# A change to a kernel

A Trainium2 kernel in raw Bass. Each change is traced through the code before it is run; then its result is given, and at the end why.

## The inputs

From the reference program:

~~~python
kernel_name = 'mk_conv_seq_d2_conv_nhwc256_r2_77eefb'
~~~

The reference program's inputs, by name, type and shape:

~~~text
x: float32 [2, 128, 128, 128]
L0_conv_n1_g: float32 [128]
L0_conv_n1_b: float32 [128]
L0_conv_n2_g: float32 [128]
L0_conv_n2_b: float32 [128]
L0_conv_w1: float32 [2, 8, 16, 16]
L0_conv_b1: float32 [2, 8, 16]
L0_conv_w2: float32 [2, 8, 16, 16]
L0_conv_b2: float32 [2, 8, 16]
L0_conv_mw1: float32 [128, 512]
L0_conv_mb1: float32 [512]
L0_conv_mw2: float32 [512, 128]
L0_conv_mb2: float32 [128]
L1_conv_n1_g: float32 [128]
L1_conv_n1_b: float32 [128]
L1_conv_n2_g: float32 [128]
L1_conv_n2_b: float32 [128]
L1_conv_w1: float32 [2, 8, 16, 16]
L1_conv_b1: float32 [2, 8, 16]
L1_conv_w2: float32 [2, 8, 16, 16]
L1_conv_b2: float32 [2, 8, 16]
L1_conv_mw1: float32 [128, 512]
L1_conv_mb1: float32 [512]
L1_conv_mw2: float32 [512, 128]
L1_conv_mb2: float32 [128]
~~~

## The kernel

This version passes the check below. Parts that the changes do not touch are left out, as marked.

~~~python
from contextlib import ExitStack
import numpy as np
import concourse.bass as bass
from concourse import mybir
F32 = mybir.dt.float32
F32R = mybir.dt.float32r
I32 = mybir.dt.int32
ALU = mybir.AluOpType
ACT = mybir.ActivationFunctionType
P = 128
IMAGES, LAYERS = 2, 2
H = W = C = 128
HALF = C // 2
BLOCK = 16
BLOCKS = HALF // BLOCK
LATENT = 4 * C
CHUNKS = LATENT // P
KWS = W // 2
ROWS = 4
TILES = H // ROWS
TOK = ROWS * W
GROUP = 4
CGROUPS = C // GROUP
BATCHES = KWS // GROUP
UNITS = 2 * BATCHES + 2
LN_EPS = 1e-5
LAM = 0.01
DC = float(np.sqrt(H * W))
# ... lines 29 to 34 stand in the diff
PRO_POOL = (2, 4, 4, 4, 1)
PRO_ACT = (2, 4, 4, 4, 1)
CONSTS = 7 * P + 2 * BLOCKS
EVEN = KWS + 1
PB = 8
R_DVE = 20
PARTS = 12
EARLY = 13
SOON = 24
V_DVE = SOON // 2 + 2
V_ACT = CGROUPS - V_DVE
R_POOL0 = TILES - R_DVE
ROW0_BATCH = 2
Z_DVE0 = TILES - sum(PRO_ACT) - sum(PRO_POOL)
SPEC_IN = 16 * 4
RAW_IN = MLP_IN = 16 * 2
X_CREDIT = 2
def row_of():
    h = np.arange(P)
    h[:HALF], h[HALF] = np.arange(1, HALF + 1), 0
    return h
def dft_constants():
    n = np.arange(P, dtype=np.float64)
    h = row_of().astype(np.float64)
    turn = 2 * np.pi / P
    scale = 1 / np.sqrt(P)
    k = np.arange(EVEN, dtype=np.float64)
    cos = np.cos(turn * np.outer(n, k)) * scale
    sin = np.sin(turn * np.outer(n, k)) * scale
    fw = np.stack([cos[:, :KWS], -sin[:, :KWS]], 2)
    fw[:, 0, 1] = cos[:, KWS]
    fh = np.concatenate([np.cos(turn * np.outer(h, k)), np.sin(turn * np.outer(h, k[1:-1]))], 1) * scale
    k_of = np.concatenate([k, -k[1:-1]])
    ih = np.concatenate([np.cos(turn * np.outer(k_of, h[:HALF + 1])),
                         np.sin(turn * np.outer(k_of, -h[HALF + 1:]))], 1) * scale
# ... lines 70 to 78 left out
class Chain:
    def __init__(self, eng, sem):
        self.eng, self.sem, self.base, self.trip, self.n = eng, sem, 0, None, 0
    def add(self, ins):
        ins.then_inc(self.sem, 1)
        self.n += 1
    def settle(self):
        at = self.base + self.n
        self.eng.wait_ge(self.sem, at if self.trip is None else self.trip * self.per + at)
# ... lines 88 to 92 left out
def afno(nc, x, consts, params, out):
    ctx = ExitStack()
    with ctx:
        top = [(nc.sbuf_base + 63) // 64 * 64]
        def at(name, shape, offset, dtype=F32):
            return nc.alloc_sbuf_tensor_at(name, shape, dtype, offset=offset)
        def size(shape):
            return int(np.prod(shape[1:])) * 4
        def sb(name, shape, dtype=F32):
            offset = top[0]
            top[0] = (offset + size(shape) + 31) // 32 * 32
            return at(name, shape, offset, dtype)
# ... lines 105 to 107 left out
        first = sb("first", [P, H, C])
# ... lines 109 to 111 left out
        for i in range(2):
            arena_at[i] = top[0]
            arena[i] = sb(f"arena{i}", [P, H, C])
# ... lines 115 to 119 left out
            return paired[s % 2]
        def spec_of(s):
            return spectra[(s + 1) % 2]
        def y_of(s):
            return columns_of[s % 2]
        def v_of(s):
            return paired[(s + 1) % 2]
        def resid_of(s):
            return arena[s % 2]
        cst = sb("cst", [P, CONSTS])
        FW, FH, IH, DE, DO, IDENT, REVERSE = (cst[:, i * P:(i + 1) * P] for i in range(7))
        mask = cst[:, 7 * P:].rearrange("p (s b) -> p s b", s=2)
        w1s = sb("w1s", [P, 2, 2, 2, HALF])
        w2s = sb("w2s", [P, 2, 2, HALF])
        wraw = sb("wraw", [P, 2, 2, 2, BLOCK])
        vectors = sb("vectors", [P, 4, 2])
        gain64, beta64, b1v, dcbias = (vectors[:, i, :] for i in range(4))
        b2rep = sb("b2rep", [P, 2, 2, HALF])
        b2cols = sb("b2cols", [P, 2, HALF, 2])
        betarow = sb("betarow", [P, C])
        gain1 = sb("gain1", [P, C])
# ... lines 141 to 148 stand in the diff
        xout = sb("xout", [P, 2, ROWS, C])
        assert top[0] <= nc.sbuf_usable_end, (top[0], nc.sbuf_usable_end)
        mw1raw = at("mw1raw", [P, LATENT], xout_at + size([P, ROWS, C]))
        o = work_at
        gsb = at("gsb", [P, 2, GROUP, P], o); o += size(gsb.shape)
        usb = at("usb", [P, 2, GROUP, P], o); o += size(usb.shape)
        osb = at("osb", [P, 2, GROUP, P], o); o += size(osb.shape)
        vsb = at("vsb", [P, 2, HALF, GROUP, 2], o); o += size(vsb.shape)
        csb = at("csb", [P, 2, HALF, GROUP, 2], o); o += size(csb.shape)
        nyq = at("nyq", [P, 2, P], o); o += size(nyq.shape)
        yedge = at("yedge", [P, 2, 2, HALF, 2], o); o += size(yedge.shape)
        tedge = at("tedge", [P, 2, 2, C], o); o += size(tedge.shape)
        assert o <= work_at + EARLY * size([P, ROWS, C])
        o = work_at
        xnext = at("xnext", [P, 4, ROWS, C], o); o += size(xnext.shape)
        gz = at("gz", [P, 4, ROWS, C], o); o += size(gz.shape)
        hn = at("hn", [P, 2, ROWS, C], o); o += size(hn.shape)
        hth = at("hth", [P, 2, TOK], o, F32R); o += size(hth.shape)
        htl = at("htl", [P, 2, TOK], o, F32R); o += size(htl.shape)
        gel = at("gel", [P, 2, CHUNKS, TOK], o); o += size(gel.shape)
        mw1h = at("mw1h", [P, LATENT], o, F32R); o += size(mw1h.shape)
# ... lines 170 to 176 stand in the diff
        prs = at("prs", [P, TILES * ROWS], o); o += size(prs.shape)
        pnm = at("pnm", [P, TILES * ROWS], o); o += size(pnm.shape)
        pva = at("pva", [P, PB * ROWS], o); o += size(pva.shape)
        pn0 = at("pn0", [P, PB * ROWS], o); o += size(pn0.shape)
        ps = ctx.enter_context(nc.psum_tensor("ps", [P, 8, 512], F32))
        between = nc.dram_tensor("between", [IMAGES, H, W, C], F32).ap()
        aside = nc.dram_tensor("aside", [IMAGES, TILES, W, ROWS, C], F32).ap()
        cst_in, mask_in = sem("cst_in"), sem("mask_in")
        x_in = [sem(f"x_in{b}") for b in range(len(BATCH))]
        spec_in, gain_in, raw_in, mlp_in = sem("spec_in"), sem("gain_in"), sem("raw_in"), sem("mlp_in")
        spec_built, dc_mm, spec_done = sem("spec_built"), sem("dc_mm"), sem("spec_done")
        st_pro, z_dve, z_act, z_pool, gz_done, r_done, r_dve = (
            sem(n) for n in ("st_pro", "z_dve", "z_act", "z_pool", "gz_done", "r_done", "r_dve"))
        s1_mm, a_act, a_dve = (sem(n) for n in ("s1_mm", "a_act", "a_dve"))
        s2_mm, m1_mm, m2_mm = sem("s2_mm"), sem("m1_mm"), sem("m2_mm")
        g_out, e_out, u_out, o_out, v_out, y_done = (
            sem(n) for n in ("g_out", "e_out", "u_out", "o_out", "v_out", "y_done"))
        t_edge, x_mm = sem("t_edge"), sem("x_mm")
        ih_mm, v_act, v_dve = sem("ih_mm"), sem("v_act"), sem("v_dve")
        mlp_w, mlp_b_mm, mlp_b = sem("mlp_w"), sem("mlp_b_mm"), sem("mlp_b")
        iw_mm, h2_done, rs_done = sem("iw_mm"), sem("h2_done"), sem("rs_done")
        iw_soon = sem("iw_soon")
        hn_done, t_mm, hi_out, lo_out = sem("hn_done"), sem("t_mm"), sem("hi_out"), sem("lo_out")
        f1_mm, gelu_out, f2_mm, x_out, mb2_done, z_new = (
            sem("f1_mm"), sem("gelu_out"), sem("f2_mm"), sem("x_out"), sem("mb2_done"), sem("z_new"))
        xn_in = [sem(f"xn_in{i}") for i in range(4)]
# ... lines 203 to 213 left out
        def rows(dram, h0, n):
            return dram[bass.ds(h0, n), :, :].rearrange("h w c -> w h c")
        def transfers(sp, dram, tile, j, r, done, row0, store):
            last = isinstance(j, int) and 4 * j + r == TILES - 1
            h0 = tile_of(j, r) * ROWS + (1 if r % 2 == 0 or last else 0)
            whole = [(rows(dram, h0, ROWS - last), tile[:, 1:] if last else tile, done)]
            if last:
                whole.append((rows(dram, 0, 1), tile[:, 0:1], row0))
            for far, near, signal in whole:
                sp.dma_start(far if store else near, near if store else far).then_inc(signal, 16)
        block = ctx.enter_context(nc.Block())
        def inverse_std(dve, chain, m2, v, y, t):
            chain.add(dve.tensor_scalar(v, m2, -0.5 / C, -0.5 * LN_EPS, ALU.mult, ALU.add))
            chain.settle()
            chain.add(dve.tensor_scalar(y.bitcast(I32), v.bitcast(I32), -0.5, MAGIC, ALU.mult, ALU.add))
            for _ in range(3):
                chain.settle()
                chain.add(dve.tensor_tensor(t, y, y, ALU.mult))
                chain.settle()
                chain.add(dve.tensor_tensor(t, t, v, ALU.mult))
                chain.settle()
                chain.add(dve.scalar_tensor_tensor(y, t, 1.5, y, ALU.add, ALU.mult))
            chain.settle()
        def spectrum_of(n):
            return n if isinstance(n, int) and n < 2 else n - 2
# ... lines 239 to 243 left out
        def pairs(row):
            return row.rearrange("p (t e) -> p t e", e=2)
        def zrow(s, h):
            return rows_of(s)[:, :, bass.ds(h, 1), :].rearrange("p t h e -> p t (h e)")
# ... lines 248 to 250 left out
        def ztile(s, h0):
            return rows_of(s)[:, :, bass.ds(h0, ROWS), :].rearrange("p t h e -> p h t e")
        def gains(g):
            return pairs(g).unsqueeze(1).to_broadcast([P, ROWS, C // 2, 2])
# ... lines 255 to 258 left out
        def _(sp):
# ... lines 260 to 303 left out
            for s, (layer, _) in enumerate(STEPS):
                last = s == len(STEPS) - 1
# ... lines 306 to 317 left out
                if not last and STEPS[s + 1][0] != layer:
                    load_gain(layer + 1)
                    load_spectral(layer + 1)
                def load(j, r):
                    sp.wait_ge(r_done, R_POOL0 + TILES * s + 4 * j + r - 3)
                    transfers(sp, source[s + 1], xnext[:, r], j, r, xn_in[r], row0_in, False)
# ... lines 324 to 326 left out
                if not last:
# ... lines 328 to 333 left out
                if not last:
                    with sp.Fori(1, TILES // 4 - 1) as j:
# ... lines 336 to 347 left out
                else:
                    with sp.Fori(0, TILES // 4 - 1) as j:
# ... lines 350 to 353 left out
            for i in range(2):
                sp.wait_ge(x_st[i], 16 * (TILES // 2) * len(STEPS))
            sp.wait_ge(row0_st, 16 * len(STEPS))
        @block.tensor
        def _(pe):
# ... lines 359 to 373 left out
            def dft_w(s):
                if s:
                    pe.wait_ge(z_new, TILES * s)
# ... lines 377 to 464 left out
            def first_pair(s, a, b):
# ... lines 466 to 470 left out
                for bank, m, h0 in ((6, DE, 0), (7, DO, H - ROWS)):
                    dst = ps[:, bank - (2 if a else 0), 0:ROWS * GROUP * (b - a)]
                    mm = pe.matmul(dst, m, v_of(s)[:, t, h0:h0 + ROWS, :], start=True, stop=True)
# ... lines 474 to 494 left out
            def idft_w(s, p):
# ... lines 496 to 499 left out
                if isinstance(p, int) and p == PAIRS - 1:
# ... lines 501 to 506 left out
            def turn(s, n, r):
                pe.wait_ge(hn_done, TILES * s + n + 1)
                if not (isinstance(n, int) and n < 2):
                    pe.wait_ge(lo_out, TILES * s + n - 1)
                for i in range(ROWS):
                    mm = pe.transpose(ps[:, 4 + r % 2, P * i:P * i + P], hn[:, r % 2, i, :], IDENT)
                mm.then_inc(t_mm, 1)
            def fc1(s, n, r, m):
                if m == 0:
                    pe.wait_ge(lo_out, TILES * s + n + 1)
                if not (isinstance(n, int) and n == 0 and m < 2):
# ... lines 518 to 522 left out
                pe.matmul(bank, l, hth[:, r % 2, :], start=False, stop=True).then_inc(f1_mm, 1)
            def fc2(s, n, r, m):
                pe.wait_ge(gelu_out, CHUNKS * TILES * s + CHUNKS * n + m + 1)
                if m == 0:
                    pe.wait_ge(x_out, X_CREDIT + TILES * s + n - 1)
                for i in range(ROWS):
                    mm = pe.matmul(ps[:, r % 2, P * i:P * i + P], gel[:, r % 2, m, P * i:P * i + P], mw2[:, m, :],
                                   start=(m == 0 and i == 0), stop=(m == CHUNKS - 1), skip_group_check=True)
                if m == CHUNKS - 1:
                    mm.then_inc(f2_mm, 1)
            def keep_warm(n):
                for _ in range(n):
                    pe.matmul(ps[:, 2, 0:P], IDENT, FH, start=True, stop=True)
            def mlp(s):
                turned(s, SOON + 3)
                first_pair(s, SOON, CGROUPS)
                mlp_bias(s)
                idft_w(s, 1)
                keep_warm(14)
                turn(s, 0, 0)
                keep_warm(5)
# ... lines 544 to 552 stand in the diff
                    known = n if isinstance(j, int) else 4
                    for m in range(CHUNKS):
                        if known + 1 < TILES:
                            fc1(s, n + 1, r + 1, m)
                        fc2(s, n, r, m)
                        if m == 0 and r % 2 == 0 and known + 4 < TILES:
                            idft_w(s, 2 * j + r // 2 + 2)
                        if m == 1 and known + 2 < TILES:
                            turn(s, n + 2, r + 2)
                with pe.Fori(0, TILES // 4 - 2) as j:
                    for r in range(4):
                        tile(j, r)
                for n in range(TILES - 8, TILES):
                    tile(n // 4, n % 4)
            pe.wait_ge(cst_in, 16)
            for s in range(len(STEPS)):
                if s == 0:
                    dc_bias(0)
                dft_w(s)
                if s and s % IMAGES == 0:
                    dc_bias(s // IMAGES)
                filter_(s)
# ... lines 575 to 577 left out
        def _(act):
# ... lines 579 to 581 left out
            def g_copy(s, n, q, first=False):
                act.wait_ge(s2_mm, 2 * BATCHES * s + spectrum_of(n) + 1)
                if first:
                    act.copy(nyq[HALF:P, q], ps[HALF:P, q, 0:P])
                else:
                    act.wait_ge(m1_mm, UNITS * s + n - 1)
                act.copy(gsb[:, q].rearrange("p j k -> p (j k)"), ps[:, q]).then_inc(g_out, 1)
            def e_copy(s, n, q, kws=GROUP):
                act.wait_ge(m1_mm, UNITS * s + n + 1)
                src = ps[:, 2 + q].rearrange("p (j k) -> p j k", j=GROUP)
                act.copy(usb[:, q, 0:kws, 0:EVEN], src[:, 0:kws, 0:EVEN]).then_inc(e_out, 1)
            def o_relu(s, n, q, kws=GROUP, first=False):
                act.wait_ge(u_out, UNITS * s + n + 1)
                if not first:
                    act.wait_ge(m2_mm, UNITS * s + n - 1)
                dst = osb[:, q, 0:kws, :].rearrange("p j k -> p (j k)")
                src = usb[:, q, 0:kws, :].rearrange("p j k -> p (j k)")
                act.activation(dst, src, ACT.Relu, bias=b1v[:, q:q + 1]).then_inc(o_out, 1)
            def v_out_(s, cg, r):
                act.wait_ge(ih_mm, CGROUPS * s + cg + 1)
                evict_v(act.copy, s, cg, r).then_inc(v_act, 1)
# ... lines 603 to 609 stand in the diff
                    row = resid_of(s)[:, bass.ds(ROWS * n + i, 1), :].rearrange("p h c -> p (h c)")
                    ins = act.activation(hn[:, r % 2, i, :], row, ACT.Identity,
                                         bias=shift[:, r // 2, r % 2 * ROWS + i:r % 2 * ROWS + i + 1],
                                         scale=rstd[:, r // 2, r % 2 * ROWS + i:r % 2 * ROWS + i + 1])
                if part:
                    ins.then_inc(hn_done, 1)
            def hi(s, n, r):
                act.wait_ge(t_mm, TILES * s + n + 1)
                act.copy(hth[:, r % 2, :], ps[:, 4 + r % 2]).then_inc(hi_out, 1)
            def gelu(s, n, r, m):
                act.wait_ge(f1_mm, CHUNKS * TILES * s + CHUNKS * n + m + 1)
                if m == 0 and not (isinstance(n, int) and n < 2):
                    act.wait_ge(f2_mm, TILES * s + n - 1)
                act.activation(gel[:, r % 2, m, :], ps[:, 2 + m % 2], ACT.Gelu, bias=mb1f[:, m:m + 1]).then_inc(
                    gelu_out, 1)
            act.dma_start(cst[:, CONSTS - 2 * BLOCKS:], consts[:, CONSTS - 2 * BLOCKS:]).then_inc(mask_in, 16)
            act.dma_start(cst[:, :CONSTS - 2 * BLOCKS], consts[:, :CONSTS - 2 * BLOCKS]).then_inc(cst_in, 16)
            for b in range(len(BATCH)):
                act.wait_ge(st_pro, b + 1)
                for t in range(sum(BATCH[:b + 1]) - PRO_ACT[b], sum(BATCH[:b + 1])):
                    for i in range(ROWS):
                        h = t * ROWS + i
                        ins = act.activation(zrow(0, h), pairs(first[:, h, :]), ACT.Identity,
                                             bias=pnm[:, h:h + 1], scale=prs[:, h:h + 1])
                    ins.then_inc(z_act, 1)
            for s in range(len(STEPS)):
                if s:
                    act.wait_ge(x_out, X_CREDIT + TILES * s)
                for q in range(2):
                    with act.Fori(0, CGROUPS // 8) as j:
# ... lines 640 to 658 left out
                def batch(b, last=False):
                    n = 2 * b + 2
                    g_copy(s, n + 1, 1)
                    e_copy(s, n, 0)
                    o_relu(s, n, 0)
                    if not last:
                        g_copy(s, n + 2, 0)
                    e_copy(s, n + 1, 1)
                    o_relu(s, n + 1, 1)
                with act.Fori(1, BATCHES - 1) as b:
                    batch(b)
                batch(BATCHES - 1, last=True)
                act.wait_ge(y_done, (UNITS + 1) * (s + 1))
                with act.Fori(0, SOON // 4) as j:
                    for r in (0, 2):
                        v_out_(s, 4 * j + r, r)
                for cg in (SOON, SOON + 2, *range(SOON + 4, CGROUPS)):
                    v_out_(s, cg, cg % 4)
                for n in range(2):
                    for part in range(2):
                        normal(s, 0, n, part)
                    if n == 0:
# ... lines 681 to 687 stand in the diff
                    n = 4 * j + r
                    known = n if isinstance(j, int) else 4
                    for m in range(CHUNKS):
                        if m == 2 and known + 2 < TILES:
                            hi(s, n + 2, (r + 2) % 4)
                        if known + 1 < TILES:
                            gelu(s, n + 1, (r + 1) % 4, m)
                        if m == 0 and known + 2 < TILES:
                            normal(s, j + (r + 2) // 4, (r + 2) % 4, 1)
# ... lines 697 to 705 stand in the diff
                    tile(TILES // 4 - 1, r)
        @block.vector
        def _(dve):
            own = Chain(dve, dve_own)
            def build_spectral(n):
                dve.wait_ge(spec_in, SPEC_IN * (n + 1))
                for part in range(PARTS):
                    build_part(part)
                build_done()
            def build_part(part):
                dst, raw = ((w1s[:, 0], wraw[:, 0]), (w1s[:, 1], wraw[:, 0]), (w2s[:, :], wraw[:, 1]))[part // 4]
                re, im = slice(0, HALF), slice(HALF, P)
                half, col, j, sign = (
                    ((re, 0, 0, 0), (re, 1, 1, 0), (im, 0, 1, 1), (im, 1, 0, 0)),
                    ((re, 0, 1, 0), (re, 1, 0, 1), (im, 0, 0, 0), (im, 1, 1, 0)),
                    ((re, 0, 0, 0), (re, 1, 1, 0), (im, 0, 1, 1), (im, 1, 0, 0)))[part // 4][part % 4]
                for q in range(2):
                    src = raw[half, j, q, :].unsqueeze(1).to_broadcast([HALF, BLOCKS, BLOCK])
                    m = mask[half, sign, :].unsqueeze(2).to_broadcast([HALF, BLOCKS, BLOCK])
                    to = dst[half, q, col, :].rearrange("p (b o) -> p b o", b=BLOCKS)
                    own.add(dve.tensor_tensor(to, src, m, ALU.mult))
            def build_done():
                own.add(dve.tensor_copy(b2cols[:, :, :, :], b2rep[:, :, :, :].rearrange("p q r c -> p q c r")))
                own.settle()
                dve.nop().then_inc(spec_built, 1)
            def scale_spectral(n):
                dve.wait_ge(dc_mm, n + 1)
                own.add(dve.tensor_scalar(dcbias[:, :], ps[:, 7, 0:2], DC, None, ALU.mult))
                own.add(dve.tensor_scalar(betarow[0:1, :], betarow[0:1, :], DC, None, ALU.mult))
                for q in range(2):
                    for kind in range(2):
                        t = w1s[:, kind, q].rearrange("p r c -> p (r c)")
                        own.add(dve.tensor_scalar(t, t, gain64[:, q:q + 1], None, ALU.mult))
                own.settle()
                dve.nop().then_inc(spec_done, 1)
            def bn(buf, row, to):
                for i in range(ROWS - 2, -1, -2):
                    src = buf[:, bass.ds(row + i, 2), :].rearrange("p h c -> p c h")
                    ins = dve.bn_stats(to[:, i:i + 2, :].rearrange("p h k -> p (h k)"), src)
                return ins
            dve.wait_ge(mask_in, 16)
            dve.nop().then_inc(x_out, X_CREDIT)
            for b in range(len(BATCH)):
# ... lines 749 to 753 left out
                for t in range(t0, t0 + BATCH[b]):
                    h = ROWS * t
                    own.add(bn(first, h, pst[:, h:h + ROWS, :]))
                own.settle()
                n = ROWS * BATCH[b]
                inverse_std(dve, own, pst[:, own_rows, 2], pva[:, 0:n], prs[:, own_rows], pn0[:, 0:n])
                dve.scalar_tensor_tensor(pnm[:, own_rows], pst[:, own_rows, 1], -1.0, prs[:, own_rows],
                                         ALU.mult, ALU.mult).then_inc(st_pro, 1)
# ... lines 762 to 765 left out
                for t in range(t0 + PRO_POOL[b], t0 + BATCH[b] - PRO_ACT[b]):
                    for i in range(ROWS):
                        h = ROWS * t + i
                        ins = dve.tensor_scalar(zrow(0, h), pairs(first[:, h, :]), pst[:, h, 1:2], prs[:, h:h + 1],
                                                ALU.subtract, ALU.mult)
                    ins.then_inc(z_dve, 1)
# ... lines 772 to 774 left out
            def residual(t):
                if t == R_POOL0:
                    dve.wait_ge(gain_in, 16)
                    own.add(dve.tensor_copy(ps[:, 7, C:2 * C], gain1[:, :]))
# ... lines 779 to 781 left out
                    own.settle()
# ... lines 783 to 786 left out
                own.add(dve.tensor_tensor(by_row(tmp), ztile(0, ROWS * t), gains(ps[:, 7, C:2 * C]), ALU.mult))
                own.settle()
                dve.tensor_tensor(first[:, h, :], first[:, h, :], tmp, ALU.add).then_inc(r_dve, 1)
            def combine(s, n, q, kws=GROUP):
# ... lines 791 to 793 left out
                ops = (ALU.add, ALU.subtract) if kws > 1 else (ALU.subtract, ALU.add)
                dve.tensor_tensor(u[:, :, EVEN:], u[:, :, 1:KWS], odd, ops[1])
                ins = dve.tensor_tensor(u[:, :, 1:KWS], u[:, :, 1:KWS], odd, ops[0])
                ins.then_inc(u_out, 1)
            def shrink(s, n, b, q, kws=GROUP):
# ... lines 799 to 802 left out
                dve.tensor_tensor(v, src, bias, ALU.add).then_inc(v_out, 1)
                dve.wait_ge(v_out, UNITS * s + n + 1)
                own.add(dve.tensor_scalar(cl, v, -LAM, LAM, ALU.max, ALU.min))
                own.settle()
                if kws == 1 or isinstance(b, int) and b == 0:
                    edge = yedge[:, 0 if kws > 1 else 1, :, :, q].rearrange("p r c -> p c r")
                    ins = dve.tensor_tensor(edge, v[:, :, 0], cl[:, :, 0], ALU.subtract)
                    if kws == 1:
                        ins.then_inc(y_done, 1)
                        return
                    own.add(ins)
# ... lines 814 to 818 left out
            def edges(s):
                dve.wait_ge(y_done, (UNITS + 1) * s + 4)
                own.settle()
                shift = yedge[0:1, 0, 0].rearrange("p c q -> p q c")
                own.add(dve.tensor_tensor(shift, shift, betarow[0:1, :].rearrange("p (q c) -> p q c", q=2), ALU.add))
                own.settle()
                for i, op in enumerate((ALU.add, ALU.subtract)):
                    ins = dve.tensor_tensor(tedge[:, i], yedge[:, :, 0].rearrange("p k c q -> p k (c q)"),
                                            yedge[:, :, 1].rearrange("p k c q -> p k (c q)"), op)
                ins.then_inc(t_edge, 1)
            def edges_out(s):
# ... lines 830 to 832 left out
                for r in range(2):
                    ins = dve.tensor_scalar(dst[:, r], src[:, r], 0.5, None, ALU.mult)
                ins.then_inc(y_done, 1)
# ... lines 836 to 838 left out
            def split_weights(s):
                dve.wait_ge(raw_in, RAW_IN * (s + 1))
                own.add(dve.tensor_scalar(mw1h[:, :], mw1raw[:, :], gain2[:, 0:1], None, ALU.mult))
                own.settle()
                dve.scalar_tensor_tensor(mw1l[:, :], mw1raw[:, :], gain2[:, 0:1], mw1h[:, :].bitcast(F32),
                                         ALU.mult, ALU.subtract).then_inc(mlp_w, 1)
            def shift_bias(s):
                dve.wait_ge(mlp_b_mm, s + 1)
                dve.tensor_tensor(mb1f[:, :], ps[:, 0, 0:CHUNKS], mb1[:, :], ALU.add).then_inc(mlp_b, 1)
# ... lines 848 to 853 left out
            def h2_evens(s, a, b):
                top, low, even, _ = first_sums(s, a, b)
                own.add(dve.tensor_tensor(top, even, top, ALU.add))
                own.add(dve.tensor_tensor(low, even[:, ::-1], low, ALU.add))
            def h2_odds(s, a, b):
                top, low, _, odd = first_sums(s, a, b)
                own.add(dve.tensor_tensor(top, odd[:, ::-1], top, ALU.add))
                own.add(dve.tensor_tensor(low, low, odd, ALU.subtract))
            def h2(s, i, h):
                dve.wait_ge(iw_mm, PAIRS * s + 2 * i + h + 1)
                last = isinstance(i, int) and 2 * i + h == PAIRS - 1
# ... lines 865 to 867 left out
                own.add(dve.tensor_tensor(top, even, top, ALU.add))
                if last:
                    dve.tensor_tensor(low[:, 0:1], odd[:, 0:1], low[:, 0:1], ALU.add)
                    own.add(dve.tensor_tensor(low[:, 1:], even[:, 2::-1], low[:, 1:], ALU.add))
                    own.settle()
                    dve.tensor_tensor(top[:, 0:3], odd[:, :0:-1], top[:, 0:3], ALU.add)
                    ins = dve.tensor_tensor(low[:, 1:], low[:, 1:], odd[:, 1:], ALU.subtract)
                else:
                    own.add(dve.tensor_tensor(low, even[:, ::-1], low, ALU.add))
                    own.settle()
                    dve.tensor_tensor(top, odd[:, ::-1], top, ALU.add)
                    ins = dve.tensor_tensor(low, low, odd, ALU.subtract)
                ins.then_inc(h2_done, 2)
            def lower(s, n, r):
                dve.wait_ge(hi_out, TILES * s + n + 1)
                dve.tensor_tensor(htl[:, r % 2, :], ps[:, 4 + r % 2], hth[:, r % 2, :].bitcast(F32),
                                  ALU.subtract).then_inc(lo_out, 1)
            def x_new(s, i, r):
                n = 4 * i + r
                known = n if isinstance(i, int) else 4
                dve.wait_ge(f2_mm, TILES * s + n + 1)
                dve.wait_ge(mb2_done, TILES * s + n + 1)
                if not (s == 0 and known < 2):
                    dve.wait_ge(x_st[r % 2], 16 * (TILES // 2 * s) + (n - r % 2) * 8)
                if s and known == 1:
                    dve.wait_ge(row0_st, 16 * s)
                t = resid_of(s)[:, bass.ds(ROWS * n, ROWS), :].rearrange("p h c -> p (h c)")
                dve.tensor_tensor(xout[:, r % 2].rearrange("p h c -> p (h c)"), ps[:, r % 2], t, ALU.add).then_inc(
                    x_out, 1)
            def last_tile(s):
# ... lines 898 to 901 left out
                dve.tensor_tensor(xout[:, 1].rearrange("p h c -> p (h c)"), ps[:, 1], t, ALU.add).then_inc(x_out, 1)
            for s in range(len(STEPS)):
                last = s == len(STEPS) - 1
# ... lines 905 to 909 left out
                elif s % IMAGES:
                    for q in range(2):
                        with dve.Fori(0, CGROUPS // 8) as j:
# ... lines 913 to 933 left out
                def batch(b, last=False):
                    for q in range(2):
                        if not (last and q):
                            combine(s, 2 * b + 3 + q, 1 - q)
                        shrink(s, 2 * b + 2 + q, b, q)
                batch(1)
                edges_out(s)
                with dve.Fori(2, BATCHES - 1) as b:
                    own.enter(b, 2, 2)
                    batch(b)
                own.leave(BATCHES - 1)
                batch(BATCHES - 1, last=True)
                dve.wait_ge(y_done, (UNITS + 1) * (s + 1))
                with dve.Fori(0, SOON // 4) as j:
                    for r in (1, 3):
                        v_out_(s, 4 * j + r, r)
                split_weights(s)
                dve.wait_ge(resid_in[0], RESID_IN[0] * (s + 1))
                v_out_(s, SOON + 1, 1)
                dve.wait_ge(iw_soon, s + 1)
                h2_evens(s, 0, SOON)
                v_out_(s, SOON + 3, 3)
                own.settle()
                h2_odds(s, 0, SOON)
                own.settle()
                def pair(i, h):
# ... lines 960 to 966 stand in the diff
                        if known:
                            h2(s, i, h)
                        else:
                            dve.wait_ge(iw_mm, PAIRS * s + 1)
                            h2_evens(s, SOON, CGROUPS)
                            own.settle()
                            h2_odds(s, SOON, CGROUPS)
                            own.settle()
# ... lines 975 to 995 stand in the diff
                        a, b = 0 if main else 2 * ROWS, 4 * ROWS if nxt else 2 * ROWS
# ... lines 997 to 1014 stand in the diff
                    for h in range(2):
                        pair(i, h)
                own.leave(PAIRS // 2 - 1)
                for q in range(PAIRS - 2, PAIRS + LAG):
                    pair(q // 2, q % 2)
                last_tile(s)
        @block.gpsimd
        def _(pool):
            def scale(s, h0, tmp):
                pool.tensor_tensor(by_row(tmp), ztile(s, h0), gains(gain1[:, :]), ALU.mult).then_inc(gz_done, 1)
            def residual(to, xtile, tmp):
                pool.tensor_tensor(to, xtile, tmp, ALU.add).then_inc(r_done, 1)
            for b in range(len(BATCH)):
                pool.wait_ge(st_pro, b + 1)
                for t in range(sum(BATCH[:b]), sum(BATCH[:b]) + PRO_POOL[b]):
                    for i in range(ROWS):
                        h = t * ROWS + i
                        ins = pool.tensor_scalar(zrow(0, h), pairs(first[:, h, :]), prs[:, h:h + 1], pnm[:, h:h + 1],
                                                 ALU.mult, ALU.add)
                    ins.then_inc(z_pool, 1)
            pool.wait_ge(gain_in, 16)
            pool.wait_ge(z_pool, sum(PRO_POOL))
            pool.wait_ge(z_act, sum(PRO_ACT))
            pool.wait_ge(z_dve, Z_DVE0)
            for t in range(R_POOL0):
                if t >= 2:
                    pool.wait_ge(r_done, t - 1)
                h = slice(ROWS * t, ROWS * t + ROWS)
                scale(0, ROWS * t, xout[:, t % 2])
                pool.wait_ge(gz_done, t + 1)
                residual(first[:, h, :], first[:, h, :], xout[:, t % 2])
            for s in range(len(STEPS)):
                last = s == len(STEPS) - 1
                if not last and STEPS[s + 1][0] != STEPS[s][0]:
# ... lines 1049 to 1059 stand in the diff
                    b = mb2rep[:, :].unsqueeze(1).to_broadcast([P, ROWS, C])
                    pool.tensor_tensor(t, t, b, ALU.add).then_inc(mb2_done, 1)
                def ready(j, r):
                    pool.wait_ge(rs_done, RS * s + 2 * (j + 1) + r // 2 + 1)
                def scaled(j, r):
                    m = 4 * j + r
                    pool.wait_ge(z_new, TILES * s + m + 1)
                    if s or m >= 4:
                        pool.wait_ge(gz_st[r], 16 * (TILES // 4 * s + j))
                    scale(s + 1, ROWS * tile_of(j, r), gz[:, r])
                def added(j, r):
                    pool.wait_ge(gz_done, R_POOL0 + TILES * s + 4 * j + r + 1)
                    residual(gz[:, r], xnext[:, r], gz[:, r])
# ... lines 1073 to 1104 stand in the diff
    import numpy as _np
    import concourse.bacc as _bacc
    from concourse import mybir as _mybir
    from concourse.bass_utils import run_bass_kernel_spmd as _run
    nc = _bacc.Bacc("TRN2", target_bir_lowering=False, num_devices=1)
    arrays = {}
    def given(name, a):
        a = _np.ascontiguousarray(a)
        arrays[f"in_{name}_dram"] = a
        return nc.dram_tensor(f"in_{name}_dram", a.shape, _mybir.dt.from_np(a.dtype), kind="ExternalInput").ap()
    def laid_out(layer):
        p = {n: _np.asarray(inputs[f"L{layer}_conv_{n}"]) for n in _PARAMS}
        def twice(a):
            return _np.concatenate([a, a], 0)
        def by_row(w):
            return w.reshape(2, 2, HALF, BLOCK).transpose(2, 0, 1, 3)
        b1 = p["b1"].reshape(2, 2, HALF).transpose(0, 2, 1).reshape(P, 2)
        return {
            "blocks": twice(_np.stack([by_row(p["w1"]), by_row(p["w2"])], 1)),
            "vectors": _np.stack([twice(p["n1_g"].reshape(2, HALF).T), twice(p["n1_b"].reshape(2, HALF).T), b1], 1),
            "b2": p["b2"].reshape(2, 2, HALF).transpose(1, 0, 2),
# ... lines 1126 to 1139 left out
~~~

## The check

Each version is built for the chip and then run in the instruction-level simulator with its race detector on. The run must end, and the outputs must be finite and agree with the reference within bounds. A version can fail by a data race, a semaphore race, a deadlock, NaN or inf, wrong values, a read of memory that it has not written, or a refusal by the build. The simulator fills memory that was never written with NaN and refuses most reads of bytes that still belong to an earlier tile.

## Change 1, to the kernel above

~~~diff
--- before.py
+++ after.py
@@ -29,6 +29,7 @@
 MAGIC = float(0x5F3759DF - 2 ** 22 - 2 ** 30)
 STEPS = [(layer, image) for layer in range(LAYERS) for image in range(IMAGES)]
 LAG = 2
+NEAR = 3
 PAIRS = TILES // 2
 RS = PAIRS + LAG
 BATCH = (4, 8, 8, 8, 4)
@@ -141,8 +142,8 @@
         columns = sb("columns", [P, 2 + CHUNKS])
         gain2, beta2, mb1 = columns[:, 0:1], columns[:, 1:2], columns[:, 2:]
         mb1f = sb("mb1f", [P, CHUNKS])
-        stats = sb("stats", [P, 2, 4 * ROWS, 3])
-        rstd = sb("rstd", [P, 2, 4 * ROWS])
+        stats = sb("stats", [P, 3, 4 * ROWS, 3])
+        rstd = sb("rstd", [P, 3, 4 * ROWS])
         var = sb("var", [P, 4 * ROWS])
         nt0 = sb("nt0", [P, 4 * ROWS])
         xout_at = top[0]
@@ -170,7 +171,7 @@
         mw1l = at("mw1l", [P, LATENT], o, F32R); o += size(mw1l.shape)
         mw2 = at("mw2", [P, CHUNKS, C], o); o += size(mw2.shape)
         mb2rep = at("mb2rep", [P, C], o); o += size(mb2rep.shape)
-        shift = at("shift", [P, 2, 4 * ROWS], o); o += size(shift.shape)
+        shift = at("shift", [P, 3, 4 * ROWS], o); o += size(shift.shape)
         assert o <= work_end
         o = arena_at[1]
         pst = at("pst", [P, TILES * ROWS, 3], o); o += size(pst.shape)
@@ -544,9 +545,10 @@
                 pe.wait_ge(mlp_w, s + 1)
                 for m in range(CHUNKS):
                     fc1(s, 0, 0, m)
+                    if m == 0:
+                        turn(s, 1, 1)
                     if m == 1:
                         pe.wait_ge(mlp_b, s + 1)
-                        turn(s, 1, 1)
                 pe.wait_ge(mlp_in, MLP_IN * (s + 1))
                 def tile(j, r):
                     n = 4 * j + r
@@ -603,7 +605,8 @@
             def normal(s, j, r, part):
                 n = 4 * j + r
                 if part == 0:
-                    act.wait_ge(rs_done, RS * s + 2 * j + r // 2 + 1)
+                    late = not isinstance(j, int) or n // 2 > NEAR
+                    act.wait_ge(rs_done, RS * s + 2 * j + r // 2 + 1 + late)
                     if not (isinstance(j, int) and n < 2):
                         act.wait_ge(t_mm, TILES * s + n - 1)
                 for i in (2 * part, 2 * part + 1):
@@ -681,7 +684,7 @@
                         hi(s, 0, 0)
                 act.wait_ge(mlp_b, s + 1)
                 for m in range(CHUNKS):
-                    if m == 2:
+                    if m == 1:
                         hi(s, 1, 1)
                     gelu(s, 0, 0, m)
                 def tile(j, r):
@@ -697,9 +700,9 @@
                         if m == 3 and known + 3 < TILES:
                             normal(s, j + (r + 3) // 4, (r + 3) % 4, 0)
                 normal(s, 0, 2, 0)
-                for r in range(4):
-                    tile(0, r)
-                with act.Fori(1, TILES // 4 - 1) as j:
+                for n in range(8):
+                    tile(n // 4, n % 4)
+                with act.Fori(2, TILES // 4 - 1) as j:
                     for r in range(4):
                         tile(j, r)
                 for r in range(4):
@@ -960,7 +963,8 @@
                     q = 2 * i + h
                     known = q if isinstance(i, int) else 4
                     main = known < PAIRS
-                    nxt = not last and known >= LAG
+                    nxt = not last and LAG <= known <= PAIRS
+                    near = known > NEAR
                     if main:
                         if known >= 2:
                             dve.wait_ge(hn_done, TILES * s + 2 * q - 2)
@@ -975,21 +979,24 @@
                             dve.nop().then_inc(h2_done, 2)
                     if 1 <= known <= PAIRS:
                         lower(s, 2 * q - 2, (2 * h - 2) % 4)
-                    if 3 <= known <= PAIRS or last and known > PAIRS:
+                    if known >= 3:
                         x_new(s, i + (2 * h - 5) // 4, (2 * h - 5) % 4)
                     if main:
                         dve.wait_ge(h2_done, TILES * s + 2 * q + 2)
                         for e in range(2):
                             ins = bn(resid_of(s), (4 * i + 2 * h + e) * ROWS, stats[:, h, e * ROWS:(e + 1) * ROWS, :])
-                    if nxt and known >= 4:
-                        dve.wait_ge(z_new, TILES * s + 2 * q - 6)
+                    if nxt and near:
+                        dve.wait_ge(z_new, TILES * s + 2 * q - 4)
                     if nxt:
                         for e in range(2):
-                            dve.wait_ge(xn_in[2 * h + e], 16 * (TILES // 4 * s + i))
-                            if isinstance(i, int) and 2 * (q - LAG) + e == TILES - 1:
+                            r = 2 * (1 - h if near else h) + e
+                            dve.wait_ge(xn_in[r], 16 * (TILES // 4 * s + i + (h if near else 0)))
+                            if isinstance(i, int) and 2 * (q - 1) + e == TILES - 1:
                                 dve.wait_ge(row0_in, 16 * (s + 2))
                             rows_ = slice((2 + e) * ROWS, (3 + e) * ROWS)
-                            ins = bn(xnext[:, 2 * h + e], 0, stats[:, h, rows_, :])
+                            ins = bn(xnext[:, r], 0, stats[:, h, rows_, :])
+                    if known == 1:
+                        lower(s, 1, 1)
                     if main or nxt:
                         own.add(ins)
                         own.settle()
@@ -997,18 +1004,30 @@
                         inverse_std(dve, own, stats[:, h, a:b, 2], var[:, a:b], rstd[:, h, a:b], nt0[:, a:b])
                         dve.scalar_tensor_tensor(shift[:, h, a:b], stats[:, h, a:b, 1], -1.0, rstd[:, h, a:b],
                                                  ALU.mult, ALU.mult).then_inc(rs_done, 1)
-                    if 1 <= known <= PAIRS:
+                    if 1 < known <= PAIRS:
                         lower(s, 2 * q - 1, (2 * h - 1) % 4)
-                    if known > PAIRS and not last:
-                        x_new(s, i + (2 * h - 5) // 4, (2 * h - 5) % 4)
                     if known >= 2:
                         x_new(s, i + (2 * h - 4) // 4, 2 * h)
+                def nearer():
+                    for e in range(2):
+                        dve.wait_ge(xn_in[e], 16 * (TILES // 4 * s + 2))
+                        ins = bn(xnext[:, e], 0, stats[:, 2, (2 + e) * ROWS:(3 + e) * ROWS, :])
+                    own.add(ins)
+                    own.settle()
+                    a, b = 2 * ROWS, 4 * ROWS
+                    inverse_std(dve, own, stats[:, 2, a:b, 2], var[:, a:b], rstd[:, 2, a:b], nt0[:, a:b])
+                    dve.scalar_tensor_tensor(shift[:, 2, a:b], stats[:, 2, a:b, 1], -1.0, rstd[:, 2, a:b],
+                                             ALU.mult, ALU.mult).then_inc(rs_done, 1)
                 pair(0, 0)
                 shift_bias(s)
                 pair(0, 1)
                 dve.wait_ge(resid_in[1], RESID_IN[1] * (s + 1))
                 pair(1, 0)
                 pair(1, 1)
+                if not last:
+                    nearer()
+                else:
+                    dve.nop().then_inc(rs_done, 1)
                 dve.wait_ge(resid_in[2], RESID_IN[2] * (s + 1))
                 with dve.Fori(2, PAIRS // 2 - 1) as i:
                     own.enter(i, 2 * 14, 2)
@@ -1049,11 +1068,13 @@
                     pool.wait_ge(gain_in, 16 * 2)
                 pool.wait_ge(mlp_in, MLP_IN * (s + 1))
                 def z_rows(j, r):
+                    p = 2 * j + r // 2
+                    h = p % 2 if p < 2 else 2 if p == 2 else (p + 1) % 2
                     h0 = ROWS * tile_of(j, r)
                     for k in range(ROWS):
                         row = (2 + r % 2) * ROWS + k
-                        ins = pool.tensor_scalar(zrow(s + 1, h0 + k), pairs(xnext[:, r, k, :]), rstd[:, r // 2, row:row + 1],
-                                                 shift[:, r // 2, row:row + 1], ALU.mult, ALU.add)
+                        ins = pool.tensor_scalar(zrow(s + 1, h0 + k), pairs(xnext[:, r, k, :]), rstd[:, h, row:row + 1],
+                                                 shift[:, h, row:row + 1], ALU.mult, ALU.add)
                     ins.then_inc(z_new, 1)
                 def bias(s, j, r):
                     t = resid_of(s)[:, bass.ds(ROWS * (4 * j + r), ROWS), :]
@@ -1073,32 +1094,28 @@
                 def biased(n):
                     pool.wait_ge(hn_done, TILES * s + n + 1)
                     bias(s, n // 4, n % 4)
-                for n in range(TILES):
-                    j, r = n // 4 - 1, n % 4
-                    if j >= 0 and not last:
-                        ready(j, r)
-                        z_rows(j, r)
-                        scaled(j, r)
-                    if n >= 2:
-                        biased(n - 2)
-                    if j >= 0 and not last:
-                        added(j, r)
+                if last:
+                    for n in range(TILES):
+                        biased(n)
+                    continue
                 j = TILES // 4 - 1
-                if not last:
-                    ready(j, 0)
-                    z_rows(j, 0)
-                    z_rows(j, 1)
-                for n in (TILES - 2, TILES - 1):
+                for n in range(TILES - 4):
+                    ready(n // 4, n % 4)
+                    z_rows(n // 4, n % 4)
+                    scaled(n // 4, n % 4)
                     biased(n)
-                if not last:
-                    ready(j, 2)
-                    z_rows(j, 2)
-                    z_rows(j, 3)
-                    scaled(j, 0)
-                    for r in range(4):
-                        if r < 3:
-                            scaled(j, r + 1)
-                        added(j, r)
+                    added(n // 4, n % 4)
+                for r in (0, 2):
+                    ready(j, r)
+                    z_rows(j, r)
+                    z_rows(j, r + 1)
+                    biased(4 * j + r)
+                    biased(4 * j + r + 1)
+                scaled(j, 0)
+                for r in range(4):
+                    if r < 3:
+                        scaled(j, r + 1)
+                    added(j, r)
     return nc
 _PARAMS = ["n1_g", "n1_b", "n2_g", "n2_b", "w1", "b1", "w2", "b2", "mw1", "mb1", "mw2", "mb2"]
 def kernel(**inputs):
~~~

### Trace

1. Hunks in order.
- Constants: `NEAR = 3`.
- SBUF: `stats`, `rstd`, `shift` grow from 2 to 3 slots.
- PE: `turn(s, 1, 1)` moves from m == 1, after the `mlp_b` wait, to m == 0.
- ACT `normal`: the `rs_done` wait gains `late`. `hi(s, 1, 1)` moves from m == 2 to m == 1. Eight tiles are peeled instead of four.
- DVE `pair`: `nxt` becomes `LAG <= known <= PAIRS`; `near` is added; `x_new`, the `z_new` wait, the xn slot, and `lower(s, 1, 1)` move. `nearer()` is added after pair 3, or a nop on `rs_done` when last.
- Pool: `z_rows` picks slot h, and the tile loop is rebuilt.

2. Counts of `rs_done`. RS = PAIRS + LAG = 18 per step. When not last: main pairs are q = 0..15, nxt is q = 2..16. Each pair with `main or nxt` gives one increment, so q = 0..16 gives 17, and `nearer` adds one: 18. When last: q = 0..15 gives 16, plus the nop 17; no step follows. The base RS*s holds.

3. Which pair normalises which next-tile pair (p, tiles 2p and 2p+1)? q = 2, 3 (not near): r = 2h+e, wait count i = 1, so p = 0, 1. `nearer`: e = 0, 1, count TILES/4*s + 2, so p = 2 (tiles 8, 9). q = 4 (near, h = 0, i = 2): r = 2+e, count 2, so tiles 4, 5, 6, 7 in j = 0, 1: slots 2, 3 filled twice means j = 1, tiles 6, 7, p = 3. Slots 0, 1 at count 2 are j = 1, tiles 4, 5, p = 2. Correction to `nearer`: tiles 4, 5, p = 2. For q = 2, i = 1, count 1: tiles 0, 1; q = 3: tiles 2, 3. q = 5 (h = 1, i = 2): r = e, count 3, tiles 8, 9, p = 4. So p = q - 1 for q >= 4; q = 16 gives p = 15. `2 * (q - 1) + e == TILES - 1` at q = 16, e = 1 selects the last tile. Coverage is complete, p = 0..15.

4. Pool's slot: p < 2 uses p % 2, matching q = 2, 3 (h = 0, 1). p = 2 uses slot 2. p >= 3 uses (p + 1) % 2 = q % 2 = h. Rows (2 + r % 2)*ROWS match (2 + e)*ROWS. Agreement. j is a Python int there (`n // 4`), so the conditional is legal.

5. `ready(j, r)`: value 2(j+1) + r//2 + 1 = p + 3. p = 0 needs 3: increments q = 0, 1, 2 give 3. p = 1 needs 4 (q = 3). p = 2 needs 5 (`nearer`). p = 3 needs 6 (q = 4). p = 15 needs 18 (q = 16). All exact, and rs_done comes from DVE instructions alone in one queue. The increment is on the `shift` write, whose inputs were settled.

6. ACT `normal` part 0: n//2 = pair q; needs q + 1 + late. q = 0..3 need 1..4; q = 4 needs 6, since `nearer` is the fifth. In the looped body j is a register when known: are all register-j calls at q > 3? Loop tiles j >= 2: `normal(s, j + (r+3)//4, ...)` gives n + 3 >= 11, q >= 5. Peeled tiles n = 0..7 call integers up to n = 10; tile 5 calls n = 8, q = 4 > 3, late. The arithmetic `+ late` with a bool is 0 or 1. The Fori runs j = 2..6, then `tile(TILES // 4 - 1, r)`. In tile, `known = n if isinstance(j, int) else 4`. Fine. For integer j the wait on f2 in `gelu` is skipped for n < 2, as tests expect.

7. `late` in the last step: the nop adds the fifth. Can the nop's increment fire before pair 3's `shift` completes? A nop is a sequencer instruction, so the Trainium skill's PSUM page says such an increment may fire while an earlier engine instruction is in flight. Then rs_done could reach 18*3 + 4 through q = 0, 1, 2 and the nop, before pair 3's write.
ACT's wait for q = 3 is 4 + RS*s: `normal(s, 1, 2, 0)` waits for 54 + 4. Increments from pair(1,1): its last `rs_done` increment is on the `shift` instruction, followed by `lower(s, 5, 1)`, with `dve.wait_ge(hi_out, ...)`, then `x_new` once (for known >= 2: tile 2; the x_new for known >= 3, tile 2*3-5 = 1, comes before).
The nop follows x_new of tile 2, which waits f2_mm >= 3, mb2_done and x_st. Does any of these imply pair 3's shift has finished? `hi_out` for tile 5 needs t_mm of tile 5, which needs hn_done of tile 5, tile 5 = q 2. Not q = 3. `x_new` tile 2 needs f2 of tile 2: not q = 3 either. So no semaphore ties the nop to the shift write.

8. Is it nonetheless ordered by engine instructions between? Between `shift` and the nop come `lower` and `x_new` instructions on DVE. The sequencer dispatches in order, but a nop waits only for dispatch. `x_new` could still be queued when the nop fires. The existing code has the pattern `own.settle()` then `dve.nop().then_inc(spec_built, 1)`; there the settle waits for completion first. Also `dve.nop().then_inc(h2_done, 2)` exists in `pair`. In the new line no settle precedes.
Does a wait sit on the sequencer or on the engine instruction? `dve.wait_ge` is a separate instruction in the queue: x_new's waits need f2_mm of tile 2, held by the sequencer until satisfied. The shift was dispatched before `lower`'s wait and `x_new`'s wait. With those waits usually long, shift will have completed in practice, yet a strict detector wants an ordered chain.

9. Does the detector's notion of order count the same-engine queue? Semaphore increments from one engine: the shift increment fires at completion in FIFO order, the nop's at sequencer time. Another `nop` in the passing code, `dve.nop().then_inc(x_out, X_CREDIT)`, runs before all x_out work, so it does not settle the matter. `dve.nop().then_inc(h2_done, 2)` shares h2_done with increments on engine instructions, in lines not fully printed; the passing version thus has a nop increment mixed with engine ones on one semaphore. The waits there, `h2_done, TILES*s + 2*q + 2`, would face the same question, and that passes; the condition around it (`known` else branch) follows `own.settle()`, though h2's own increments are not in `own`. For q = 0 the nop is the first increment of the step, and the previous step's h2_done increments have all been waited for. So it is not precedent.
Is the nop ordered with a wait? Its own chain: after the x_new waits. For q = 3 the count 58 may be met by q0, q1, q2, nop on paper. What first waits on 58: `normal(s, 1, 2, 0)`, n = 6, called in tile 3 (n + 3 = 6) at m == 3.
x_new of tile 2 waits `f2_mm >= 3`, f2 of tile 2 needs gelu of tile 2 m = 3; in ACT's order, tile(n) issues gelu(n + 1), so gelu tile 2 is in tile 1. Tile 1, m = 3, calls normal n = 4. PE f2 of tile 2 comes after fc1 of tile 3, interleaved. None needs n = 6. So the order is not enforced through ACT.

10. Memory order and progress otherwise. DVE `z_new` wait: near q = 4 waits z_new >= 2q - 4 = 4, so slots 0 (p = 0) and 1 (p = 1) are read; slot h of q = 4 last held p = 0; q = 5 waits 6 (p = 0..2), slot 1 held p = 1; q = 6 waits 8 (p up to 3), slot 0 held p = 3. Sound. `nearer` slot 2 in step s + 1: z_new of the earlier step is complete via `dft_w` and later chains.
main rewriting `stats[:, h, a]`, `rstd` for tile q: guarded by `hn_done >= 2q - 2`, i.e. tiles to 2q - 3, q - 2's. Fine.
Deadlock: Pool tile n: ready(p), z_rows, scaled, biased(n), added. biased(0) now follows ready needing rs_done 3, q = 2; does pair 2 or earlier need mb2_done? x_new for known 2 comes after its rs_done: tile 0. Good. q = 3 x_new tile 1, before its bn: needs mb2_done 2; Pool tile 1: ready p = 0 only, fine; q = 3 needs rs 4 for Pool tile 2. x_new tile 2 after shift: good. q = 4 x_new tile 3: Pool p = 1, fine; `nearer` precedes it. q = 4 needs z_new 4: fine. Generally x_new 2q - 5 before needs Pool tile 2q - 5, p = q - 3, available; x_new 2q - 4 needs p = q - 2, available. xn slot load waits r_done for m - 4's residual; q = 5 needs tiles 8, 9, whose loads wait r_done through about tile 5; Pool `added` 5 precedes with p = 2 done. q = 5's load for tile 9: r_done R_POOL0 + TILES*s + 4j + r - 3 = R_POOL0 + TILES*s + 6. Fine.

11. PE turn(s, 1, 1) at m == 0 writes bank 5. mb1 bias sits in bank 0 and the fc1 banks are 2, 3: no clash. It waits hn_done 2; ACT issues normal(1) before tile work and after hi(0). fc1's m = 0 needs lo_out 1: DVE's q = 1 issues lower(0), and `lower(s, 1, 1)` waits hi_out 2, ACT m == 1 hi(1) comes after gelu(0, 0), which needs f1_mm and mlp_b: shift_bias ran before pair 1. No cycle. DVE q = 1 lower sits before rs_done 2, and `normal(0, 2, 0)` waits rs_done 2 after that on ACT. Free.

12. Weighing. Counts, slots and progress agree. The remaining hazard is the bare nop on `rs_done` in the last step: a sequencer-side increment sharing a semaphore with in-flight engine increments. The wait at RS*s + 4 could be met by it. Against that, the `lower` and `x_new` waits lie between, and only `f2_mm`, `mb2_done`, `x_st` and `hi_out` chains separate them; for the simulator, with in-order DVE processing, the nop may count as ordered. The riskiest access for a pass is ACT reading `rstd[:, 1]` of q = 3, closed by `late` only if nop follows shift. The forecast leans to a pass, with a semaphore race as the leading alternative.

Verdict before the run: it passes the check (chance of passing: 66 in 100).

### Result

The version failed with a semaphore race.

~~~text
SemaphoreRace: Activation (I-9794) waits for semaphore $143 rs_done >= 58, which can be met by DVE (I-13816) (incremented it to 58) and also by DVE (I-13823) (incremented it to 59): on hardware the wait may pass after either.
~~~

## Trying a fix

Step 7 found it. ACT's wait for 58 is 18 * 3 + 4; DVE (I-13816), pair 3's `shift` write, reaches 58, and (I-13823), the unsettled nop, reaches 59. The nop needs its own wait for `RS * s + 4`, which leaves the count that `late` expects intact.

~~~diff
--- before.py
+++ after.py
@@ -1028,4 +1028,5 @@
                     nearer()
                 else:
+                    dve.wait_ge(rs_done, RS * s + 4)
                     dve.nop().then_inc(rs_done, 1)
                 dve.wait_ge(resid_in[2], RESID_IN[2] * (s + 1))
~~~

Pairs 0 to 3 supply exactly four increments before the new wait, so it cannot starve, and the nop becomes ordered after all the increments that ACT's wait for 58 counts. The last step still totals 17, and ACT's final wait, 54 + 17, is reachable. No memory is added. The remaining risk is another fault later in the last step; the earlier steps share most of its code, which favours a pass. Chance of passing: 90 in 100.

The patched version passed the check.

The run confirms that ordering the nop after pair 3's increment removes the race, and that none shows later in the last step; the patched version was not run on a chip. The patch cures the fault and keeps all of the change. It gives up only DVE's freedom to run on before pair 3's `shift` write has completed, in the last step. The change's other hunks passed together, and none was tested alone.

## Why change 1 failed

The deciding rule is on the PSUM page of the Trainium skill: a nop is a sequencer instruction, and its increment may fire once earlier instructions are dispatched, not complete. Before the change the printed `rs_done` increments all came from the `shift` writes themselves, so each was raised by the completion of the data it announces.

By the skill's rule a chip could be harmed: ACT could read stale `shift` for tile 6 (not run).

The trace in hindsight. Step 7 found the fault, including the count of 58 from three pairs plus the nop, and steps 8 and 9 found nothing between them that orders the two. Step 12 then discounted it with "the nop may count as ordered" under "in-order DVE processing". That was assumed, against the nop rule that step 7 had itself cited. Step 8's remark that `shift` will have completed "in practice" is timing, not order.

Step 12 also errs in saying that the read of `rstd[:, 1]` is "closed by `late` only if nop follows shift": for n = 6, `n // 2 > NEAR` is 3 > 3, false, so `late` adds nothing. It also names the wrong operand: `inverse_std` ends with `chain.settle()`, so `rstd[:, 1]` is complete before the nop, and the access at risk is the read of `shift[:, 1]`.

The contrast was printed: `own.settle()` stands before `dve.nop().then_inc(spec_built, 1)` and `dve.nop().then_inc(spec_done, 1)`, and the new nop had no such wait until the patched version gave it one on `rs_done`.

To carry over. When a change pads a semaphore count with an increment on a nop, as large as the others (here +1 each), check each wait that does not count the nop's increment: that increment must be ordered after the wait, or after the increments that the wait counts. A wait for completion in front of the nop, direct or through a chain of semaphores, gives the second order; dispatch order and waits that imply neither do not.
